# A change to a kernel

A Trainium2 kernel in raw Bass. Each change is traced through the code before it is run; then its result is given, and at the end why.

## The inputs

From the reference program:

~~~python
kernel_name = 'mk_xattn_ffn_d1_seqx_r2_272f84'
~~~

The reference program's inputs, by name, type and shape:

~~~text
x: float32 [2, 1024, 2048]
ctx_4096: float32 [2, 2048, 2048]
L0_xattn_x1_scale: float32 [1]
L0_xattn_x1_zp: float32 [1]
L0_xattn_x2_scale: float32 [1]
L0_xattn_x2_zp: float32 [1]
L0_ffn_W_base: float32 [2048, 2048]
L0_ffn_b_base: float32 [2048]
L0_ffn_W_router: float32 [8, 2048]
L0_ffn_lora_A: float32 [8, 16, 2048]
L0_ffn_lora_B: float32 [8, 2048, 16]
~~~

## The kernel

This version passes the check below. Parts that the changes do not touch are left out, as marked.

~~~python
import concourse.bass as bass
from concourse import mybir
from contextlib import ExitStack
FP32 = mybir.dt.float32
FP16 = mybir.dt.float16
I32 = mybir.dt.int32
U8 = mybir.dt.uint8
ALU = mybir.AluOpType
ACT = mybir.ActivationFunctionType
AX = mybir.AxisListType
P = 128
BATCH = 2
TOKENS = 1024
D = 2048
KT = D // P
JT = D // P
CH = 512
NC = TOKENS // CH
# ... lines 19 to 23 left out
RING = 4
NQ = 3
TT = TOKENS // P
E, R = 8, 16
AR = E * R + E
AR1 = AR + 1
# ... lines 30 to 33 left out
HALF = KT // 2
PAIRS = KT // 2
STEPS = BATCH * JT
GROUPS = [[0, 1, 2]] + [[n] for n in range(3, JT)] + [[JT, JT + 1]] + [[n] for n in range(JT + 2, STEPS)]
# ... lines 38 to 40 left out
ROWS = BATCH * TT
EXPONENT = 0x7F800000
def xattn_ffn(nc, x, xT, ctx, s1, z1, s2, z2, w_t, w_n, bias, ar, b_t, outT):
    es = ExitStack()
    with es:
# ... lines 46 to 51 left out
        def place(name, shape, dtype, offset):
            return nc.alloc_sbuf_tensor_at(name, shape, dtype, offset=offset)
        def small(name, shape, dtype=FP32):
# ... lines 55 to 57 left out
            return place(name, shape, dtype, take(name, n * (2 if dtype == FP16 else 4)))
        XB = [take(f"xb{b}", JT * 2 * TOKENS * 2) for b in range(BATCH)]
        Q = take("q", KT * QW * 2)
        C = take("c", 2 * KT * P * 4)
        CR = take("cr", NQ * KT * P * 2)
        CU = take("cu", KT * P)
        ACC = take("acc", TOKENS * 4)
        XT = take("xt", 3 * TOKENS * 4)
        x2p = [place(f"x2p{b}", [P, JT, 2, TOKENS], FP16, XB[b]) for b in range(BATCH)]
        q1T = [place("q1T0", [P, KT, QW], FP16, XB[1]), place("q1T1", [P, KT, QW], FP16, Q)]
        ROW_AT = [XB[0], XB[1] + KT * QW * 2]
        ROW_SLOTS = [7, 2]
        rows = [[place(f"rows{b}_{s}", [P, D], FP32, ROW_AT[b] + s * D * 4) for s in range(ROW_SLOTS[b])] for b in range(BATCH)]
        q1u = [[place(f"q1u{b}_{s}", [P, D], U8, ROW_AT[b] + ROW_SLOTS[b] * D * 4 + s * D) for s in range(2)] for b in range(BATCH)]
        q1w = [[place(f"q1w{b}_{s}", [P, D // 2], FP16, ROW_AT[b] + ROW_SLOTS[b] * D * 4 + s * D) for s in range(2)] for b in range(BATCH)]
        ar_f = place("ar_f", [P, KT, AR], FP32, ROW_AT[1] + 2 * D * 4 + 2 * D)
        ctx_f = [place(f"ctx_f{s}", [P, KT * P], FP32, C + s * KT * P * 4) for s in range(2)]
        ctx_u = place("ctx_u", [P, KT * P], U8, CU)
        ctx_q = [place(f"ctx_q{s}", [P, KT, P], FP16, CR + s * KT * P * 2) for s in range(NQ)]
        xt = [place(f"xt{s}", [P, TOKENS], FP32, XT + s * TOKENS * 4) for s in range(3)]
        acc = place("acc", [P, TOKENS], FP32, ACC)
        ar_p = [small(f"ar_p{s}", [P, KT, AR1], FP16) for s in range(2)]
        w_p = [[place(f"w_p{s}_{h}", [P, KT, P], FP16, Q + (2 * s + h) * KT * P * 2) for h in range(2)] for s in range(2)]
        w_f = [place(f"w_f{s}", [P, HALF, P], FP32, Q + 4 * KT * P * 2 + s * HALF * P * 4) for s in range(2)]
        w_r = [place(f"w_r{s}", [P, D // 2], FP32, Q + 4 * KT * P * 2 + (2 + s) * HALF * P * 4) for s in range(2)]
        hwT = [place(f"hwT{h}", [P, BATCH * TOKENS], FP16, C + h * BATCH * TOKENS * 2) for h in range(2)]
        shiftB = place("shiftB", [P, BATCH * TOKENS], FP32, C + BATCH * TOKENS * 4)
        rstdB = place("rstdB", [P, BATCH * TOKENS], FP32, CR)
        meanB = place("meanB", [P, BATCH * TOKENS], FP32, CR + BATCH * TOKENS * 4)
# ... lines 87 to 92 stand in the diff
        b_f = [place(f"b_f{s}", [P, P], FP32, TAIL + s * P * 4) for s in range(2)]
        b_p = [[place(f"b_p{s}_{h}", [P, P], FP16, TAIL + 2 * P * 4 + (2 * s + h) * P * 2) for h in range(2)] for s in range(2)]
        ident16 = small("ident16", [P, P], FP16)
        identF = small("identF", [P, P])
        ones16 = small("ones16", [P, P], FP16)
# ... lines 98 to 100 left out
        mean1 = small("mean1", [P, BATCH * TT])
        std1 = small("std1", [P, BATCH * TT])
        lnt = small("lnt", [P, 2, 8])
        par = small("par", [P, 25])
        asum = small("asum", [P, AR])
        nat = small("nat", [P, 2, BATCH * TT])
        nv = small("nv", [P, BATCH, 8, TT])
        LATE = CR + 2 * BATCH * TOKENS * 4
        natT = place("natT", [3 * TT, BATCH, P], FP32, LATE)
        bnd = small("bnd", [P, TT])
        red = small("red", [P, 4])
        spread = small("spread", [P, 2 * P])
        colt = small("colt", [P, 2])
        lower = small("lower", [P, E, E])
        logit = place("logit", [P, TT, E], FP32, LATE + BATCH * P * 4)
        rank = place("rank", [P, TT, E], FP32, LATE + BATCH * P * 4 + TT * E * 4)
        ex = place("ex", [P, TT, E], FP32, LATE + BATCH * P * 4 + 2 * TT * E * 4)
        tile1 = small("tile1", [P, 2, TT])
        bias_s = small("bias_s", [P, JT])
# ... lines 120 to 123 left out
        h_max = small("h_max", [P, 2])
        h_exp = small("h_exp", [P, 2])
        hsc = small("hsc", [P, BATCH, 2])
# ... lines 127 to 137 left out
        pair = [es.enter_context(nc.psum_tensor(f"pair{i}", [P, 2 * CH], FP32)) for i in range(4)]
        bank = [pair[i // 2][:, (i % 2) * CH:(i % 2 + 1) * CH] for i in range(8)]
        scratch = nc.dram_tensor("scratch", [8, P], FP32, kind="Internal").ap()
        nat_rows = nc.dram_tensor("nat_rows", [BATCH, 3, TOKENS], FP32, kind="Internal").ap()
        def sem(name):
            return es.enter_context(nc.semaphore(name))
# ... lines 144 to 147 left out
        rows_landed = [[sem(f"rows_landed{b}_{s}") for s in range(ROW_SLOTS[b])] for b in range(BATCH)]
        ln_stat = sem("ln_stat")
        ln_newton = sem("ln_newton")
        ln_var = sem("ln_var")
        ln_std = sem("ln_std")
        ln_scale = sem("ln_scale")
        q1_bytes = sem("q1_bytes")
# ... lines 155 to 162 stand in the diff
        ctx_ready = sem("ctx_ready")
        col_ready = sem("col_ready")
        col_added = sem("col_added")
        xt_landed = [sem(f"xt_landed{s}") for s in range(3)]
        y_ready = sem("y_ready")
# ... lines 168 to 175 left out
        ar_max = sem("ar_max")
        ar_scaled = sem("ar_scaled")
        ar_hi = sem("ar_hi")
        ar_lo = sem("ar_lo")
        asum_ready = sem("asum_ready")
# ... lines 181 to 185 left out
        hw_ready = sem("hw_ready")
        hw_step = sem("hw_step")
        nat_prev = sem("nat_prev")
        b_step = sem("b_step")
        pool_step = sem("pool_step")
# ... lines 191 to 198 stand in the diff
        nat_turned = sem("nat_turned")
        nat_copied = sem("nat_copied")
        nat_out = sem("nat_out")
        spread_landed = [sem(f"spread_landed{b}") for b in range(BATCH)]
        wr_landed = [sem(f"wr_landed{s}") for s in range(2)]
# ... lines 204 to 214 left out
        g_taken = sem("g_taken")
# ... lines 216 to 219 left out
        H_BANKS = [[6, 0, 1], [2, 3, 4]]
        def h_tile(b, t):
            return bank[H_BANKS[b][t // 3]][:, (t % 3) * AR1:(t % 3 + 1) * AR1]
        def nat_bank(b):
            return bank[(7, 0)[b]]
# ... lines 225 to 231 stand in the diff
        @block.sync
        def _(sp):
            def load_rows(T):
                b = T // TT
                s, use = T % ROW_SLOTS[b], (T % TT) // ROW_SLOTS[b]
                if use:
                    sp.wait_ge(q1_bytes, T - ROW_SLOTS[b] + 1)
                sp.dma_start(rows[b][s][:, :], x[T, :, :]).then_inc(rows_landed[b][s], 16)
            def load_ctx(n):
                if n >= 2:
                    sp.wait_ge(ctx_bytes, n - 1)
                sp.dma_start(ctx_f[n % 2][:, :], ctx[n // JT, n % JT, :, :, :].rearrange("p k n -> p (k n)")).then_inc(ctx_landed[n % 2], 16)
            def load_xt(n):
                if n >= 3:
                    sp.wait_ge(sq_done, n - 2)
                    sp.wait_ge(lo_done, n - 2)
                b, j = n // JT, n % JT
                sp.dma_start(xt[n % 3][:, :], xT[j * P:(j + 1) * P, b * TOKENS:(b + 1) * TOKENS]).then_inc(xt_landed[n % 3], 16)
            load_rows(0)
            sp.wait_ge(par_landed, 16 * 4)
# ... lines 252 to 263 left out
            sp.dma_start(bias_s[:, :], bias).then_inc(par_landed, 16)
# ... lines 265 to 270 left out
            sp.dma_start(ar_f[:, :, :], ar).then_inc(ar_landed, 16)
# ... lines 272 to 277 left out
            def settle():
                sp.wait_ge(par_landed, 16 * 5)
            def load_w(j, before):
                for s in range(2):
                    if before is not None:
                        sp.wait_ge(w_summed, 2 * before - 1 + s)
                    settle()
                    sp.dma_start(w_r[s][:, :], w_n[bass.ds(j * P, P), s * (D // 2):(s + 1) * (D // 2)]).then_inc(wr_landed[s], 16)
                for s in range(2):
                    if before is not None:
                        sp.wait_ge(w_lo, 2 * before - 1 + s)
                    settle()
                    sp.dma_start(w_f[s][:, :, :],
                                 w_t[bass.ds(j, 1), :, s * HALF:(s + 1) * HALF, :].rearrange("a p k o -> (a p) k o")
                                 ).then_inc(wf_landed[s], 16)
            def load_b(j, slot, before):
                if before is not None:
                    sp.wait_ge(b_step, before)
                settle()
                sp.dma_start(b_f[slot][:, :], b_t[:, bass.ds(j * P, P)]).then_inc(b_landed[slot], 16)
            sp.wait_ge(y_ready, len(ORDER))
            load_w(0, None)
            sp.wait_ge(sq_done, STEPS - 2)
# ... lines 301 to 306 stand in the diff
                sp.wait_ge(nat_out, 16 * (b + 1))
                for m, dst in enumerate((rstdB, meanB, shiftB)):
                    sp.dma_start(dst[:, b * TOKENS:(b + 1) * TOKENS],
                                 nat_rows[b, m:m + 1, :].to_broadcast([P, TOKENS])).then_inc(spread_landed[b], 16)
            def store(j, n, c):
                sp.wait_ge(u_ready, n + 1)
                settle()
                sp.dma_start(outT[bass.ds(j * P, P), c * CH:(c + 1) * CH], u[c][:, :]).then_inc(stored[c], 16)
# ... lines 315 to 321 stand in the diff
                    for c in range(4):
# ... lines 323 to 329 stand in the diff
                second(i, False)
            second(JT // 2 - 1, True)
            for c in range(4):
                sp.wait_ge(stored[c], 16 * JT)
        @block.scalar
        def _(act):
            A = nc.scalar
            for i, src in enumerate((s1, z1, s2, z2)):
                act.dma_start(par[:, i:i + 1], src.rearrange("(a b) -> a b", a=1).to_broadcast([P, 1])).then_inc(par_landed, 16)
            act.wait_ge(ones_set, 1)
            A.activation(colt[:, 0:1], onesF[:, :], ACT.Sqrt)
            def ln_std_of(T):
                act.wait_ge(ln_var, T + 1)
                A.activation(std1[:, T:T + 1], lnt[:, T % 2, 0:1], ACT.Sqrt).then_inc(ln_std, 1)
# ... lines 344 to 351 left out
            def ln_copy(T):
                b, t = T // TT, T % TT
                act.wait_ge(q1_turned, T + 1)
                A.activation(q1T[b][:, :, t * P:(t + 1) * P].rearrange("p (m e) t -> p m e t", e=2),
                             bank[6].bitcast(U8).rearrange("p (m t e) -> p m e t", m=PAIRS, e=2),
                             ACT.Identity, bias=LO1).then_inc(q1T_copied, 1)
# ... lines 358 to 366 left out
            def hi_of(n):
                b, j = n // JT, n % JT
# ... lines 369 to 376 left out
            ln_std_of(0)
            act.wait_ge(par_step, 3)
            ln_bytes_of(0)
            ln_std_of(1)
            ln_copy(0)
            ctx_bytes_of(0)
            for T in range(1, TT):
                if T + 1 < TT:
                    ln_std_of(T + 1)
                ln_bytes_of(T)
                if T >= 2:
                    ln_copy(T - 1)
                if T in (3, 5):
# ... lines 390 to 398 stand in the diff
                sq_of(n)
                if n + 4 < STEPS:
                    ctx_bytes_of(n + 4)
                if n % 2 == 0 and T < ROWS:
                    ln_bytes_of(T)
                if n % 2 and T < ROWS:
                    ln_copy(T)
                if n == JT + 7:
                    act.wait_ge(ar_scaled, 1)
                    A.activation(ar_p[0][:, :, 0:AR], ar_f[:, :, :], ACT.Copy, scale=asc[:, 0:1]).then_inc(ar_hi, 1)
            def w_sums(j):
                for s in range(2):
                    act.wait_ge(wr_landed[s], 16 * (j + 1))
                    act.wait_ge(w_step, 4 * j + 1 + s)
                    A.activation(w_r[s][:, :], w_r[s][:, :], ACT.Copy, accum_out=wst[:, s, 1:2]).then_inc(w_summed, 1)
# ... lines 414 to 419 left out
            w_sums(0)
            w_high(0, 0)
            for b in range(BATCH):
                act.wait_ge(nat_step, 4 * b + 3)
                A.activation(nv[:, b, 2, :], nv[:, b, 1, :], ACT.Sqrt).then_inc(nat_std, 1)
                act.wait_ge(route_step, 14 * b + 10)
# ... lines 426 to 432 stand in the diff
                    j = 2 * i + jj + 1
                    w_sums(j + 1)
                    act.wait_ge(g_ready, 4 * j)
                    w_high(j + 1, jj)
        @block.vector
        def _(dve):
            V = nc.vector
            def ln_stats_of(T):
                b, s = T // TT, T % 2
                row = rows[b][T % ROW_SLOTS[b]]
                dve.wait_ge(rows_landed[b][T % ROW_SLOTS[b]], 16 * ((T % TT) // ROW_SLOTS[b] + 1))
                for q in range(4):
                    ins = V.bn_stats(stats[s][:, q, :], row[:, q * 512:(q + 1) * 512])
                ins.then_inc(ln_stat, 1)
                if T >= 2:
                    dve.wait_ge(q1_bytes, T - 1)
                dve.wait_ge(ln_stat, 2 * T + 1)
                V.memset(lnt[:, s, 7:8], 0.0)
                V.bn_aggr(mv[s][:, :], stats[s][:, :, :].rearrange("p a m -> p (a m)")).then_inc(ln_stat, 1)
                dve.wait_ge(ln_stat, 2 * T + 2)
                V.tensor_copy(mean1[:, T:T + 1], mv[s][:, 0:1])
                V.tensor_scalar(lnt[:, s, 0:1], mv[s][:, 1:2], EPS, None, ALU.add).then_inc(ln_var, 1)
            def ln_scale_of(T):
                s = T % 2
                dve.wait_ge(ln_std, T + 1)
                V.reciprocal(lnt[:, s, 1:2], std1[:, T:T + 1]).then_inc(ln_newton, 1)
                dve.wait_ge(ln_newton, 3 * T + 1)
                V.tensor_scalar(lnt[:, s, 2:3], lnt[:, s, 1:2], lnt[:, s, 1:2], lnt[:, s, 0:1], ALU.mult, ALU.mult).then_inc(ln_newton, 1)
                dve.wait_ge(ln_newton, 3 * T + 2)
                V.tensor_scalar(lnt[:, s, 3:4], lnt[:, s, 2:3], -0.5, 1.5, ALU.mult, ALU.add).then_inc(ln_newton, 1)
                dve.wait_ge(ln_newton, 3 * T + 3)
                V.scalar_tensor_tensor(lnt[:, s, 4:5], lnt[:, s, 3:4], lnt[:, s, 1:2], IS1, ALU.mult, ALU.mult)
                V.scalar_tensor_tensor(lnt[:, s, 6:7], lnt[:, s, 3:4], lnt[:, s, 1:2], NIS1, ALU.mult, ALU.mult).then_inc(ln_shift, 1)
                dve.wait_ge(ln_shift, T + 1)
                V.scalar_tensor_tensor(lnt[:, s, 5:6], mv[s][:, 0:1], lnt[:, s, 6:7], Z1, ALU.mult, ALU.add).then_inc(ln_scale, 1)
            def bound(b):
                m = mean1[:, b * TT:(b + 1) * TT]
                v = 6 * b
                V.scalar_tensor_tensor(bnd[:, :], m, -1.0, m, ALU.mult, ALU.max).then_inc(bound_step, 1)
                dve.wait_ge(bound_step, v + 1)
                V.scalar_tensor_tensor(bnd[:, :], std1[:, b * TT:(b + 1) * TT], SQRT_D, bnd[:, :], ALU.mult, ALU.add).then_inc(bound_step, 1)
                dve.wait_ge(bound_step, v + 2)
# ... lines 475 to 483 stand in the diff
                V.reciprocal(red[:, 3:4], red[:, 2:3])
                V.tensor_scalar(xs[:, b, 1:2], red[:, 2:3], 2.0 ** -14, None, ALU.mult).then_inc(nat_prev, 1)
                dve.wait_ge(nat_prev, b + 1)
                V.tensor_scalar(xs[:, b, 0:1], red[:, 3:4], 2.0 ** 14, None, ALU.mult).then_inc(xscale_ready, 1)
# ... lines 488 to 492 left out
            def take_y(n, c):
# ... lines 494 to 499 left out
                if c == NCH - 1:
                    if n >= 2:
                        dve.wait_ge(col_added, n - 1)
                    V.tensor_scalar(colt[:, n % 2:n % 2 + 1], bank[at % RING][:, WIDTH[c]:WIDTH[c] + 1], ND1S, None, ALU.mult).then_inc(col_ready, 1)
                t = slice(c * W3, c * W3 + WIDTH[c])
                V.scalar_tensor_tensor(xt[n % 3][:, t], bank[at % RING][:, 0:WIDTH[c]], S12, xt[n % 3][:, t], ALU.mult, ALU.add).then_inc(y_taken, 1)
            def lo_of(n):
                b, j = n // JT, n % JT
# ... lines 508 to 510 left out
            def acc_of(n):
                b, j = n // JT, n % JT
# ... lines 513 to 521 left out
            V.memset(ones16[:, :], 1.0).then_inc(ones_set, 1)
            ln_stats_of(0)
# ... lines 524 to 535 left out
            V.tensor_copy(ident16[:, :], identF[:, :])
            V.tensor_scalar(LO2, C2, -1.0, None, ALU.mult).then_inc(par_step, 1)
            dve.wait_ge(par_step, 3)
            ln_scale_of(0)
            ln_stats_of(1)
            for b in range(BATCH):
# ... lines 542 to 562 left out
            for T in range(2, TT):
                ln_stats_of(T)
# ... lines 565 to 568 left out
                ln_scale_of(T - 1)
            take_y(1, 0)
            ln_scale_of(TT - 1)
            bound(0)
            def ar_bound():
                V.memset(ar_p[0][:, :, AR:AR1], 1.0)
                V.memset(ar_p[1][:, :, AR:AR1], 0.0)
                dve.wait_ge(ar_landed, 16)
# ... lines 577 to 585 stand in the diff
                V.reciprocal(red[:, 3:4], red[:, 2:3])
                V.tensor_scalar(asc[:, 1:2], red[:, 2:3], 2.0 ** -14, None, ALU.mult).then_inc(ar_max, 1)
                dve.wait_ge(ar_max, 5)
                V.tensor_scalar(asc[:, 0:1], red[:, 3:4], 2.0 ** 14, None, ALU.mult).then_inc(ar_scaled, 1)
            def ar_low():
# ... lines 591 to 610 stand in the diff
            for n in range(3, STEPS):
                T = TT + n // 2
                if n == JT + 1:
                    take_y(n, 1)
                    xscale(1)
# ... lines 616 to 624 left out
                if n % 2 and T < ROWS:
                    ln_scale_of(T)
                lo_of(n - 1)
                if n == JT:
# ... lines 629 to 632 left out
                if n % 2 == 0 and T < ROWS:
                    ln_stats_of(T)
                if n == JT - 1:
                    bound(1)
                if n == JT:
# ... lines 638 to 640 left out
                if n == JT + 4:
                    ar_bound()
                if n == JT + 6:
                    ar_scale()
                if n == JT + 8:
# ... lines 646 to 648 left out
            def w_bound_of(j, slot):
                for s in range(2):
                    dve.wait_ge(wr_landed[s], 16 * (j + 1))
                    V.tensor_reduce(wst[:, s, 0:1], w_r[s][:, :], AX.X, ALU.max, apply_absolute_value=True).then_inc(w_step, 1)
                dve.wait_ge(b_landed[slot], 8 * (j + 2 - slot))
                V.tensor_reduce(wst[:, 0, 2:3], b_f[slot][:, :], AX.X, ALU.max, apply_absolute_value=True).then_inc(b_step, 1)
                dve.wait_ge(w_step, 4 * j + 2)
                dve.wait_ge(b_step, 4 * j + 1)
                V.tensor_scalar(w_max[:, 0:1], wst[:, 0, 0:1], wst[:, 1, 0:1], 1e-30, ALU.max, ALU.max)
                V.tensor_scalar(w_max[:, 1:2], wst[:, 0, 2:3], 1e-30, None, ALU.max).then_inc(w_bound, 1)
                dve.wait_ge(w_summed, 2 * j + 2)
                V.tensor_scalar(wst[:, slot, 6:7], wst[:, 0, 1:2], wst[:, 1, 1:2], -1.0, ALU.add, ALU.mult)
            def w_scale_of(j, slot):
                dve.wait_ge(w_in, 16 * (j + 1))
                V.tensor_reduce(w_exp[:, 0, :], spread[:, :].rearrange("p (q a) -> p a q", a=2), AX.X, ALU.max).then_inc(w_step, 1)
                dve.wait_ge(w_step, 4 * j + 3)
                V.tensor_scalar(w_exp[:, 0, :].bitcast(I32), w_exp[:, 0, :].bitcast(I32), EXPONENT, None, ALU.bitwise_and).then_inc(w_step, 1)
                dve.wait_ge(w_step, 4 * j + 4)
                V.reciprocal(w_exp[:, 1, :], w_exp[:, 0, :])
                V.tensor_scalar(wsc[:, slot, 1, :], w_exp[:, 0, :], 2.0 ** -14, None, ALU.mult).then_inc(b_step, 1)
                dve.wait_ge(b_step, 4 * j + 2)
                V.tensor_scalar(wsc[:, slot, 0, :], w_exp[:, 1, :], 2.0 ** 14, None, ALU.mult).then_inc(w_scaled, 1)
                dve.wait_ge(w_scaled, j + 1)
                V.tensor_scalar(b_p[slot][0][:, :], b_f[slot][:, :], wsc[:, slot, 0, 1:2], None, ALU.mult).then_inc(b_step, 1)
                dve.wait_ge(b_step, 4 * j + 3)
                V.scalar_tensor_tensor(b_p[slot][1][:, :], b_f[slot][:, :], wsc[:, slot, 0, 1:2], b_p[slot][0][:, :],
                                       ALU.mult, ALU.subtract).then_inc(b_step, 1)
            def w_low(j, slot):
                for s in range(2):
                    dve.wait_ge(w_hi, 2 * j + s + 1)
                    V.scalar_tensor_tensor(w_p[slot][1][:, s * HALF:(s + 1) * HALF, :].rearrange("p k o -> p (k o)"),
                                           w_f[s][:, :, :].rearrange("p k o -> p (k o)"), wsc[:, slot, 0, 0:1],
# ... lines 681 to 693 stand in the diff
                dve.wait_ge(h_ready, (b + 1) * TT)
                for q, n in enumerate(H_BANKS[b]):
                    t0, t1 = 3 * q, min(3 * q + 3, TT)
                    V.tensor_scalar(nv[:, b, MEAN, t0:t1],
                                    bank[n][:, 0:(t1 - t0) * AR1].rearrange("p (t r) -> p t r", r=AR1)[:, :, AR],
# ... lines 699 to 722 left out
                V.memset(red[:, 2:3], 0.0).then_inc(nat_ready, 1)
            def route(b):
                w = 14 * b
                for t in range(TT):
                    h = h_tile(b, t)
                    if t == 0 and b > 0:
                        dve.wait_ge(h_turned, NC * b)
                    V.scalar_tensor_tensor(cent[:, t, :, :].rearrange("p e r -> p (e r)"), asum[:, 0:E * R],
                                           nv[:, b, NSM, t:t + 1], h[:, 0:E * R], ALU.mult, ALU.add)
                    V.scalar_tensor_tensor(logit[:, t, :], asum[:, E * R:AR],
                                           nv[:, b, NSM, t:t + 1], h[:, E * R:AR], ALU.mult, ALU.add)
                V.memset(red[:, 0:1], 0.0).then_inc(route_step, 1)
                dve.wait_ge(route_step, w + 6)
                V.tensor_tensor(logit[:, :, :], logit[:, :, :],
                                tile1[:, 0, :].unsqueeze(2).to_broadcast([P, TT, E]), ALU.mult).then_inc(route_step, 1)
                dve.wait_ge(route_step, w + 7)
                other = logit[:, :, :].unsqueeze(2).to_broadcast([P, TT, E, E])
                own = logit[:, :, :].unsqueeze(3).to_broadcast([P, TT, E, E])
                V.tensor_tensor(gt[:, :, :, :], other, own, ALU.is_gt)
                V.tensor_tensor(eq[:, :, :, :], other, own, ALU.is_equal)
                V.tensor_reduce(tile1[:, 1, :], logit[:, :, :], AX.X, ALU.max).then_inc(route_step, 1)
                dve.wait_ge(route_step, w + 8)
                V.tensor_tensor(eq[:, :, :, :], eq[:, :, :, :], lower[:, :, :].unsqueeze(1).to_broadcast([P, TT, E, E]), ALU.mult).then_inc(route_step, 1)
                dve.wait_ge(route_step, w + 9)
                V.tensor_tensor(gt[:, :, :, :], gt[:, :, :, :], eq[:, :, :, :], ALU.add)
                V.tensor_tensor(logit[:, :, :], logit[:, :, :],
                                tile1[:, 1, :].unsqueeze(2).to_broadcast([P, TT, E]), ALU.subtract).then_inc(route_step, 1)
                dve.wait_ge(route_step, w + 10)
                V.tensor_reduce(rank[:, :, :], gt[:, :, :, :], AX.X, ALU.add)
                dve.wait_ge(route_exp, b + 1)
                V.memset(red[:, 0:1], 0.0).then_inc(route_step, 1)
# ... lines 754 to 757 left out
                V.tensor_reduce(tile1[:, 0, :], ex[:, :, :], AX.X, ALU.add).then_inc(route_step, 1)
# ... lines 759 to 763 left out
                V.tensor_tensor(ex[:, :, :], ex[:, :, :], tile1[:, 1, :].unsqueeze(2).to_broadcast([P, TT, E]), ALU.mult).then_inc(hw_step, 1)
                dve.wait_ge(hw_step, 2 * b + 2)
                for t in range(TT):
                    ins = V.tensor_tensor(cent[:, t, :, :], cent[:, t, :, :], ex[:, t, :].unsqueeze(2).to_broadcast([P, E, R]), ALU.mult)
                ins.then_inc(hw_ready, 1)
            def h_bound_of(b):
# ... lines 770 to 788 stand in the diff
                    n = NC * b + c
                    dve.wait_ge(h_turned, n + 1)
                    V.tensor_scalar(hwT[0][:, t], h_turned_bank(b, c)[:, :], hsc[:, b, 0:1], None, ALU.mult).then_inc(h_split, 1)
                    dve.wait_ge(h_split, 2 * n + 1)
                    V.scalar_tensor_tensor(hwT[1][:, t], h_turned_bank(b, c)[:, :], hsc[:, b, 0:1], hwT[0][:, t],
                                           ALU.mult, ALU.subtract).then_inc(h_split, 1)
# ... lines 795 to 800 stand in the diff
            route(1)
            h_bound_of(1)
            def out_of(n, j, c, slot, stored_at, first_time):
                b, cc = c // NC, c % NC
                t = slice(c * CH, (c + 1) * CH)
                src = x2p[b][:, bass.ds(j, 1), :, cc * CH:(cc + 1) * CH]
                if stored_at is not None:
                    dve.wait_ge(stored[c], stored_at)
                if first_time:
# ... lines 810 to 818 left out
                V.scalar_tensor_tensor(sq[:, :], base_bank(c)[:, :], wsc[:, slot, 1, 0:1], sq[:, :], ALU.mult, ALU.add).then_inc(g_taken, 1)
                dve.wait_ge(g_taken, n + 1)
                V.tensor_tensor(sq[:, :], sq[:, :], rstdB[:, t], ALU.mult).then_inc(g_step, 1)
                dve.wait_ge(g_step, 2 * n + 2)
                dve.wait_ge(u_step, 3 * n + 3)
                V.scalar_tensor_tensor(u[c][:, :], sq[:, :], bias_s[:, bass.ds(j, 1)], u[c][:, :], ALU.add, ALU.add).then_inc(u_ready, 1)
            def second_j(j, jj, prep, first_time):
                s_at = None if first_time else 16 * j
# ... lines 827 to 836 stand in the diff
                    w_low(j + 1, 1 - jj)
                out_of(4 * j + 2, j, 2, jj, s_at, first_time)
                out_of(4 * j + 3, j, 3, jj, s_at, first_time)
            second_j(0, 0, True, True)
            with dve.Fori(0, JT // 2 - 1) as i:
                for jj in range(2):
                    second_j(2 * i + 1 + jj, 1 - jj, True, False)
            second_j(JT - 1, 1, False, False)
        @block.gpsimd
        def _(pool):
            G = nc.gpsimd
            G.memset(identF[:, :], 1.0).then_inc(pool_step, 1)
            pool.wait_ge(pool_step, 1)
            G.affine_select(out=identF[:, :], in_=identF[:, :], pattern=[[-1, P]], compare_op=ALU.is_equal, fill=0.0,
# ... lines 851 to 854 left out
                            base=0, channel_multiplier=0).then_inc(const_ready, 1)
            def roundtrip(src, done, value, row, out_sem, in_sem, count):
                a = src.shape[1]
                pool.wait_ge(done, value)
# ... lines 859 to 872 stand in the diff
            pe.wait_ge(par_step, 3)
            def turn(T):
                b = T // TT
                pe.wait_ge(q1_bytes, T + 1)
                if T >= 1:
                    pe.wait_ge(q1T_copied, T)
                dst = bank[6].bitcast(FP16)
                for m in range(PAIRS):
                    ins = M.transpose(dst[:, m * P:(m + 1) * P], q1w[b][T % 2][:, m * P:(m + 1) * P], ident16[:, :])
                ins.then_inc(q1_turned, 1)
            def row_sum(T):
                b, t = T // TT, T % TT
                pe.wait_ge(q1T_copied, T + 1)
                for k in range(KT):
                    ins = M.matmul(bank[7][:, T:T + 1], q1T[b][:, k, t * P:(t + 1) * P], ones16[:, 0:1], start=(k == 0), stop=(k == KT - 1))
                return ins
            def chunk(n, c):
                b, at = n // JT, POS[n, c]
                if c == 0:
                    pe.wait_ge(ctx_ready, n + 1)
                pe.wait_ge(q1T_copied, b * TT + NEED[c])
                if at >= RING:
                    pe.wait_ge(y_taken, at - RING + 1)
                for k in range(KT):
                    ins = M.matmul(bank[at % RING][:, 0:W3], ctx_q[n % NQ][:, k, :], q1T[b][:, k, c * W3:(c + 1) * W3],
                                   start=(k == 0), stop=(k == KT - 1))
                ins.then_inc(y_ready, 1)
            def stat_sums(b):
                pe.wait_ge(acc_done, (b + 1) * JT)
                for t in range(TT):
# ... lines 903 to 908 stand in the diff
                    row_sum(T - 1)
                if T == 3:
                    chunk(0, 0)
                if T == 5:
# ... lines 913 to 918 stand in the diff
            chunk(2, 1)
            pe.wait_ge(par_step, 8)
            for n in range(3):
                chunk(n, 2)
            for n in range(3, STEPS):
                m = (n - 2) // 2
                if n == JT:
                    chunk(n, 0)
                    chunk(n + 1, 0)
                    turn(TT + m)
                    chunk(n, 1)
# ... lines 930 to 935 stand in the diff
                    row_sum(TT + m)
                    continue
                chunk(n, 0)
                if n == 3:
                    turn(TT)
                chunk(n, 1)
                if n % 2 == 0 and m < TT:
# ... lines 943 to 956 stand in the diff
                    for q, (xh, ah) in enumerate(((0, 0), (1, 0), (0, 1))):
                        for k in range(KT):
# ... lines 959 to 1002 stand in the diff
            base_tile(0, 0, True)
            base_tile(1, 1, False)
            with pe.Fori(1, JT // 2) as i:
                base_tile(2 * i, 0, False)
                base_tile(2 * i + 1, 1, False)
def kernel(**inputs):
# ... lines 1009 to 1013 left out
    x = g["x"].reshape(BATCH * TT, P, D)
    W = g["L0_ffn_W_base"]
    arrays = {
        "x": x,
        "xT": g["x"].reshape(-1, D).T,
        "ctx": g["ctx_4096"].reshape(BATCH, KT, P, JT, P).transpose(0, 3, 2, 1, 4),
        "s1": g["L0_xattn_x1_scale"], "z1": g["L0_xattn_x1_zp"],
        "s2": g["L0_xattn_x2_scale"], "z2": g["L0_xattn_x2_zp"],
        "w_t": W.reshape(JT, P, KT, P).transpose(0, 3, 2, 1),
        "w_n": W,
        "bias": g["L0_ffn_b_base"].reshape(JT, P).T,
        "ar": np.concatenate([g["L0_ffn_lora_A"].reshape(E * R, D), g["L0_ffn_W_router"]]).reshape(AR, KT, P).transpose(2, 1, 0),
# ... lines 1026 to 1033 left out
    args.append(nc.dram_tensor("outT", (D, BATCH * TOKENS), mb.dt.float32, kind="ExternalOutput").ap())
# ... lines 1035 to 1037 left out
    return np.ascontiguousarray(outT.T).reshape(BATCH, TOKENS, D)
~~~

## The check

Each version is built for the chip and then run in the instruction-level simulator with its race detector on. The run must end, and the outputs must be finite and agree with the reference within bounds. A version can fail by a data race, a semaphore race, a deadlock, NaN or inf, wrong values, a read of memory that it has not written, or a refusal by the build. The simulator fills memory that was never written with NaN and refuses most reads of bytes that still belong to an earlier tile. The race detector takes semaphore waits and drains, with what follows from them, as order. Queue order serves between TensorE's matmuls and transposes, except in the row-tile case below; on another engine it does not order a compute instruction's write after an earlier compute instruction's read, whatever the distance. It also counts as data races, when nothing orders them, two engines on one PSUM bank and 32-partition quadrant, reads included; two matmuls from different row tiles of one tiling mode into one bank and quadrant; and two Pool instructions in which different Q7 cores both read or both write the same 16 partitions, the cores being counted from each operand's start partition. A wait on an engine's compute instruction covers its earlier compute instructions. Most reads of SBUF or PSUM bytes last written under another tensor's name are refused, padding included.

## Change 1, to the kernel above

~~~diff
--- before.py
+++ after.py
@@ -87,6 +87,7 @@
         gt = place("gt", [P, TT, E, E], FP32, XT)
         eq = place("eq", [P, TT, E, E], FP32, XT + CH * 4)
         cent = place("cent", [P, TT, E, R], FP32, XT + 2 * CH * 4)
+        h_wide = place("h_wide", [P, P], FP32, XT + CH * 4)
         u = [place(f"u{s}", [P, CH], FP32, XT + s * CH * 4) for s in range(4)]
         sq = place("sq", [P, CH], FP32, XT + 4 * CH * 4)
         TAIL = XT + 5 * CH * 4
@@ -155,8 +156,8 @@
         q1_turned = sem("q1_turned")
         q1T_copied = sem("q1T_copied")
         bound_step = sem("bound_step")
-        bound_out = sem("bound_out")
-        bound_in = sem("bound_in")
+        bound_wide = sem("bound_wide")
+        bound_turned = sem("bound_turned")
         xscale_ready = sem("xscale_ready")
         ctx_landed = [sem(f"ctx_landed{s}") for s in range(2)]
         ctx_bytes = sem("ctx_bytes")
@@ -191,8 +192,7 @@
         nat_ready = sem("nat_ready")
         h_step = sem("h_step")
         h_bound = sem("h_bound")
-        h_out = sem("h_out")
-        h_in = sem("h_in")
+        h_spread = sem("h_spread")
         h_turned = sem("h_turned")
         h_split = sem("h_split")
         g_step = sem("g_step")
@@ -225,7 +225,11 @@
         def h_turned_bank(b, c):
             return bank[(6, 0)[c] if b == 0 else (2, 3)[c]]
         def base_bank(c):
-            return bank[(5, 7)[c % 2]]
+            return bank[(5, 7, 6, 0)[c]]
+        def bound_bank(i):
+            return bank[(4, 6, 6)[i]][:, 0:P]
+        def h_bound_bank(b):
+            return bank[(1, 0)[b]][:, 3 * P:4 * P]
         def lora_bank(c):
             return bank[(1, 4)[c % 2]]
         block = es.enter_context(nc.Block())
@@ -301,6 +305,7 @@
             sp.wait_ge(lo_done, STEPS - 2)
             load_b(0, 0, None)
             load_b(1, 1, None)
+            load_w(1, 1)
             def spread_rows(b):
                 sp.wait_ge(nat_copied, b + 1)
                 sp.dma_start(nat_rows[b].rearrange("m (t p) -> (m t) p", p=P), natT[:, b, :]).then_inc(nat_out, 16)
@@ -315,7 +320,7 @@
             def second(i, last):
                 for jj in range(2):
                     j = 2 * i + jj
-                    if not (last and jj == 1):
+                    if not (last and jj == 1) and not (isinstance(j, int) and j == 0):
                         load_w(j + 1, j + 1)
                     if isinstance(j, int) and j == 0:
                         spread_rows(1)
@@ -323,7 +328,6 @@
                         store(j, 4 * j + c, c)
                     if not last:
                         load_b(j + 2, jj, 4 * j + 4)
-            sp.wait_ge(h_in, 16)
             spread_rows(0)
             second(0, False)
             with sp.Fori(1, JT // 2 - 1) as i:
@@ -390,9 +394,11 @@
                     ctx_bytes_of(T // 2)
             ln_copy(TT - 1)
             ctx_bytes_of(3)
+            ln_std_of(TT)
+            ln_std_of(TT + 1)
             for n in range(STEPS):
                 T = TT + n // 2
-                if n % 2 == 0 and T < ROWS:
+                if n % 2 == 0 and n >= 4 and T < ROWS:
                     ln_std_of(T)
                 col_add_of(n)
                 hi_of(n)
@@ -426,7 +432,8 @@
                 A.activation(ex[:, :, :], logit[:, :, :], ACT.Exp).then_inc(route_exp, 1)
                 act.wait_ge(nat_turned, b + 1)
                 A.activation(natT[:, b, :], nat_bank(b)[0:3 * TT, 0:P], ACT.Copy).then_inc(nat_copied, 1)
-            w_sums(1)
+                if b == 0:
+                    w_sums(1)
             w_high(1, 1)
             with act.Fori(0, JT // 2 - 1) as i:
                 for jj in range(2):
@@ -475,9 +482,11 @@
                 V.tensor_reduce(red[:, 0:1], bnd[:, :], AX.X, ALU.max).then_inc(bound_step, 1)
                 dve.wait_ge(bound_step, v + 3)
                 V.tensor_scalar(red[:, 1:2], red[:, 0:1], YB, 1e-30, ALU.add, ALU.max).then_inc(bound_step, 1)
+                dve.wait_ge(bound_step, v + 4)
+                V.tensor_copy(spread[:, 0:P], red[:, 1:2].to_broadcast([P, P])).then_inc(bound_wide, 1)
             def xscale(b):
-                dve.wait_ge(bound_in, 16 * (b + 1))
-                V.tensor_reduce(red[:, 2:3], spread[:, 0:P], AX.X, ALU.max).then_inc(bound_step, 1)
+                dve.wait_ge(bound_turned, b + 1)
+                V.tensor_reduce(red[:, 2:3], bound_bank(b), AX.X, ALU.max).then_inc(bound_step, 1)
                 dve.wait_ge(bound_step, 6 * b + 5)
                 V.tensor_scalar(red[:, 2:3].bitcast(I32), red[:, 2:3].bitcast(I32), EXPONENT, None, ALU.bitwise_and).then_inc(bound_step, 1)
                 dve.wait_ge(bound_step, 6 * b + 6)
@@ -577,9 +586,11 @@
                 V.tensor_reduce(red[:, 0:1], ar_f[:, :, :], AX.XY, ALU.max, apply_absolute_value=True).then_inc(ar_max, 1)
                 dve.wait_ge(ar_max, 1)
                 V.tensor_scalar(red[:, 1:2], red[:, 0:1], 1e-30, None, ALU.max).then_inc(ar_max, 1)
+                dve.wait_ge(ar_max, 2)
+                V.tensor_copy(spread[:, 0:P], red[:, 1:2].to_broadcast([P, P])).then_inc(bound_wide, 1)
             def ar_scale():
-                dve.wait_ge(bound_in, 16 * 3)
-                V.tensor_reduce(red[:, 2:3], spread[:, 0:P], AX.X, ALU.max).then_inc(ar_max, 1)
+                dve.wait_ge(bound_turned, 3)
+                V.tensor_reduce(red[:, 2:3], bound_bank(2), AX.X, ALU.max).then_inc(ar_max, 1)
                 dve.wait_ge(ar_max, 3)
                 V.tensor_scalar(red[:, 2:3].bitcast(I32), red[:, 2:3].bitcast(I32), EXPONENT, None, ALU.bitwise_and).then_inc(ar_max, 1)
                 dve.wait_ge(ar_max, 4)
@@ -591,20 +602,20 @@
                 dve.wait_ge(ar_hi, 1)
                 V.scalar_tensor_tensor(ar_p[1][:, :, 0:AR], ar_f[:, :, :], asc[:, 0:1],
                                        ar_p[0][:, :, 0:AR], ALU.mult, ALU.subtract).then_inc(ar_lo, 1)
+            ln_stats_of(TT)
             take_y(0, 1)
+            xscale(0)
             take_y(2, 0)
+            ln_stats_of(TT + 1)
             take_y(1, 1)
-            xscale(0)
-            ln_stats_of(TT)
+            ln_scale_of(TT)
             take_y(2, 1)
             take_y(0, 2)
             ctx_ready_of(3)
-            ln_scale_of(TT)
             take_y(1, 2)
             ctx_ready_of(4)
             lo_of(0)
             take_y(2, 2)
-            ln_stats_of(TT + 1)
             acc_of(0)
             lo_of(1)
             acc_of(1)
@@ -681,13 +692,13 @@
                                            w_p[slot][0][:, s * HALF:(s + 1) * HALF, :].rearrange("p k o -> p (k o)"),
                                            ALU.mult, ALU.subtract).then_inc(w_lo, 1)
             w_bound_of(0, 0)
-            w_scale_of(0, 0)
-            w_low(0, 0)
             dve.wait_ge(asum_ready, 1)
             dve.wait_ge(stat_ready, BATCH)
             V.tensor_copy(asum[:, :], bank[7][:, 64:64 + AR])
             V.tensor_copy(nat[:, :, :].rearrange("p a g -> p (a g)"), bank[7][:, 0:2 * BATCH * TT]).then_inc(nat_prev, 1)
             dve.wait_ge(nat_prev, 3)
+            w_scale_of(0, 0)
+            w_low(0, 0)
             def natural(b):
                 g = slice(b * TT, (b + 1) * TT)
                 v = 4 * b - 1
@@ -770,19 +781,21 @@
                 dve.wait_ge(hw_ready, b + 1)
                 V.tensor_reduce(h_max[:, 0:1], cent[:, :, :, :].rearrange("p t e r -> p (t e r)"), AX.X, ALU.max,
                                 apply_absolute_value=True).then_inc(h_step, 1)
-                dve.wait_ge(h_step, 5 * b + 1)
-                V.tensor_scalar(h_max[:, 1:2], h_max[:, 0:1], 1e-30, None, ALU.max).then_inc(h_bound, 1)
+                dve.wait_ge(h_step, 6 * b + 1)
+                V.tensor_scalar(h_max[:, 1:2], h_max[:, 0:1], 1e-30, None, ALU.max).then_inc(h_step, 1)
+                dve.wait_ge(h_step, 6 * b + 2)
+                V.tensor_copy(h_wide[:, :], h_max[:, 1:2].to_broadcast([P, P])).then_inc(h_bound, 1)
             def h_scale_of(b):
-                dve.wait_ge(h_in, 16 * (b + 1))
-                V.tensor_reduce(h_exp[:, 0:1], spread[:, 0:P], AX.X, ALU.max).then_inc(h_step, 1)
-                dve.wait_ge(h_step, 5 * b + 2)
+                dve.wait_ge(h_spread, b + 1)
+                V.tensor_reduce(h_exp[:, 0:1], h_bound_bank(b), AX.X, ALU.max).then_inc(h_step, 1)
+                dve.wait_ge(h_step, 6 * b + 3)
                 V.tensor_scalar(h_exp[:, 0:1].bitcast(I32), h_exp[:, 0:1].bitcast(I32), EXPONENT, None, ALU.bitwise_and).then_inc(h_step, 1)
-                dve.wait_ge(h_step, 5 * b + 3)
+                dve.wait_ge(h_step, 6 * b + 4)
                 V.reciprocal(h_exp[:, 1:2], h_exp[:, 0:1])
                 V.tensor_scalar(hsc[:, b, 1:2], h_exp[:, 0:1], 2.0 ** -14, None, ALU.mult).then_inc(h_step, 1)
-                dve.wait_ge(h_step, 5 * b + 4)
+                dve.wait_ge(h_step, 6 * b + 5)
                 V.tensor_scalar(hsc[:, b, 0:1], h_exp[:, 1:2], 2.0 ** 14, None, ALU.mult).then_inc(h_step, 1)
-                dve.wait_ge(h_step, 5 * b + 5)
+                dve.wait_ge(h_step, 6 * b + 6)
             def h_split_of(b):
                 for c in range(NC):
                     t = slice((NC * b + c) * CH, (NC * b + c + 1) * CH)
@@ -795,6 +808,7 @@
             natural(0)
             route(0)
             h_bound_of(0)
+            w_bound_of(1, 1)
             h_scale_of(0)
             h_split_of(0)
             natural(1)
@@ -827,10 +841,9 @@
                 out_of(4 * j, j, 0, jj, s_at, first_time)
                 if first_time:
                     h_scale_of(1)
-                if prep:
+                    h_split_of(1)
+                elif prep:
                     w_bound_of(j + 1, 1 - jj)
-                if first_time:
-                    h_split_of(1)
                 out_of(4 * j + 1, j, 1, jj, s_at, first_time)
                 if prep:
                     w_scale_of(j + 1, 1 - jj)
@@ -859,14 +872,8 @@
                 pool.dma_start(scratch[row:row + a, :].rearrange("r p -> (r p)").rearrange("(p a) -> p a", a=a), src).then_inc(out_sem, 16)
                 pool.wait_ge(out_sem, count)
                 pool.dma_start(spread[:, 0:a * P], scratch[row:row + a, :].rearrange("r p -> (r p)").rearrange("(o q) -> o q", o=1).to_broadcast([P, a * P])).then_inc(in_sem, 16)
-            roundtrip(red[:, 1:2], bound_step, 4, 0, bound_out, bound_in, 16)
-            roundtrip(red[:, 1:2], bound_step, 10, 1, bound_out, bound_in, 32)
-            roundtrip(red[:, 1:2], ar_max, 2, 2, bound_out, bound_in, 48)
             for j in range(JT):
                 roundtrip(w_max[:, :], w_bound, j + 1, 4, w_out, w_in, 16 * (j + 1))
-                if j == 0:
-                    for b in range(BATCH):
-                        roundtrip(h_max[:, 1:2], h_bound, b + 1, 3, h_out, h_in, 16 * (b + 1))
         @block.tensor
         def _(pe):
             M = nc.tensor
@@ -903,6 +910,15 @@
                     g = BATCH * TT + b * TT + t
                     ins = M.matmul(bank[7][:, g:g + 1], acc[:, t * P:(t + 1) * P], onesF[:, 0:1], start=True, stop=True)
                 ins.then_inc(stat_ready, 1)
+            def lora_sums():
+                pe.wait_ge(ar_lo, 1)
+                for h in range(2):
+                    for k in range(KT):
+                        ins = M.matmul(bank[7][:, 64:64 + AR], ones16[:, :], ar_p[h][:, k, 0:AR], start=(h == 0 and k == 0), stop=(h == 1 and k == KT - 1))
+                ins.then_inc(asum_ready, 1)
+            def turn_bound(i):
+                pe.wait_ge(bound_wide, i + 1)
+                M.transpose(bound_bank(i), spread[:, 0:P], identF[:, :]).then_inc(bound_turned, 1)
             for T in range(TT):
                 turn(T)
                 if T >= 1:
@@ -913,6 +929,7 @@
                     chunk(1, 0)
                 if T == 6:
                     chunk(0, 1)
+                    turn_bound(0)
             chunk(2, 0)
             chunk(1, 1)
             row_sum(TT - 1)
@@ -930,6 +947,8 @@
                     continue
                 if n == JT + 1:
                     chunk(n, 1)
+                    pe.wait_ge(q1T_copied, ROWS)
+                    turn_bound(1)
                     stat_sums(0)
                     chunk(n - 1, 2)
                     chunk(n, 2)
@@ -943,14 +962,33 @@
                     turn(TT + m)
                 if n % 2 and m < TT:
                     row_sum(TT + m)
+                if n == JT + 5:
+                    turn_bound(2)
+                if n == JT + 10:
+                    lora_sums()
                 chunk(n, 2)
             def turn_nat(b):
                 pe.wait_ge(nat_ready, b + 1)
                 M.transpose(nat_bank(b)[0:3 * TT, 0:P], nv[:, b, RSX:SH + 1, :].rearrange("p m t -> p (m t)"), identF[:, :]).then_inc(nat_turned, 1)
+            def turn_h(b):
+                pe.wait_ge(hw_ready, b + 1)
+                for c in range(NC):
+                    for q in range(4):
+                        ins = M.transpose(h_turned_bank(b, c)[:, q * P:(q + 1) * P], cent[:, 4 * c + q, :, :].rearrange("p e r -> p (e r)"), identF[:, :])
+                    ins.then_inc(h_turned, 1)
+            def turn_h_bound(b):
+                pe.wait_ge(h_bound, b + 1)
+                M.transpose(h_bound_bank(b), h_wide[:, :], identF[:, :]).then_inc(h_spread, 1)
             def h_products(b):
                 for t in range(TT):
-                    if b == 1 and t == TT // 2:
+                    if b == 0 and t == 2:
+                        stat_sums(1)
+                    if b == 1 and t == 2:
                         turn_nat(0)
+                    if b == 1 and t == 5:
+                        turn_h(0)
+                    if b == 1 and t == 6:
+                        turn_h_bound(0)
                     if b == 0 and t == 3:
                         pe.wait_ge(y_taken, len(ORDER))
                         pe.wait_ge(col_ready, STEPS)
@@ -959,44 +997,34 @@
                             ins = M.matmul(h_tile(b, t), x2p[b][:, k, xh, t * P:(t + 1) * P], ar_p[ah][:, k, :],
                                            start=(k == 0 and q == 0), stop=(k == KT - 1 and q == 2))
                     ins.then_inc(h_ready, 1)
-            pe.wait_ge(ar_lo, 1)
             h_products(0)
-            for h in range(2):
-                for k in range(KT):
-                    ins = M.matmul(bank[7][:, 64:64 + AR], ones16[:, :], ar_p[h][:, k, 0:AR], start=(h == 0 and k == 0), stop=(h == 1 and k == KT - 1))
-            ins.then_inc(asum_ready, 1)
-            stat_sums(1)
             pe.wait_ge(lo_done, STEPS)
             h_products(1)
-            def turn_h(b):
-                pe.wait_ge(hw_ready, b + 1)
-                if b == 0:
-                    pe.wait_ge(nat_copied, 1)
-                for c in range(NC):
-                    for q in range(4):
-                        ins = M.transpose(h_turned_bank(b, c)[:, q * P:(q + 1) * P], cent[:, 4 * c + q, :, :].rearrange("p e r -> p (e r)"), identF[:, :])
-                    ins.then_inc(h_turned, 1)
-            turn_h(0)
             def base_tile(j, slot, first_time):
                 pe.wait_ge(w_lo, 2 * j + 2)
                 pe.wait_ge(b_step, 4 * j + 4)
                 for c in range(4):
                     b, t = c // NC, slice((c % NC) * CH, (c % NC + 1) * CH)
-                    if first_time and c % NC == 0:
-                        if b:
-                            turn_h(b)
+                    dst = base_bank(c)[:, :]
                     if first_time and c == 1:
                         turn_nat(1)
-                    dst = base_bank(c)[:, :]
-                    if not (first_time and c < 2):
-                        pe.wait_ge(g_taken, 4 * j + c - 1)
+                    if first_time and c == 2:
+                        turn_h(1)
+                        turn_h_bound(1)
+                    if first_time and c == 3:
+                        pe.wait_ge(nat_copied, 2)
+                        pe.wait_ge(h_split, 2 * NC + 1)
+                    if not first_time:
+                        pe.wait_ge(g_taken, 4 * j + c - 3)
                     for k in range(KT):
                         for q, (wh, xh) in enumerate(((0, 0), (0, 1), (1, 0))):
                             M.matmul(dst, w_p[slot][wh][:, k, :], x2p[b][:, k, xh, t], start=(k == 0 and q == 0), stop=(k == KT - 1 and q == 2))
+                    if first_time and c % NC == 0:
+                        pe.wait_ge(h_split, 2 * NC * (b + 1))
                     if first_time and c == 1:
                         pe.wait_ge(hw_ready, 2)
-                    if first_time and c % NC == 0:
-                        pe.wait_ge(h_split, 2 * NC * (b + 1))
+                    if not (first_time and c < 2):
+                        pe.wait_ge(g_taken, 4 * j + c - 1)
                     for q, (bh, hh) in enumerate(((0, 0), (0, 1), (1, 0))):
                         ins = M.matmul(lora_bank(c)[:, :], b_p[slot][bh][:, :], hwT[hh][:, c * CH:(c + 1) * CH], start=(q == 0), stop=(q == 2))
                     ins.then_inc(g_ready, 1)
~~~

### Trace

1. Hunks in the diff's order.
   - `h_wide` [P,P] FP32 is placed at `XT + CH * 4`, on the bytes of `eq` and `u[1]`.
   - Semaphores `bound_out/in` become `bound_wide/turned`; `h_out/in` become `h_spread`.
   - `base_bank` becomes banks 5, 7, 6, 0. `bound_bank` is 4, 6, 6. `h_bound_bank` is bank 1 for b=0 and bank 0 for b=1, columns 384:512.
   - SP issues `load_w(1, 1)` early, skips it in `second(0)`, and drops the `h_in` wait.
   - ACT moves `ln_std_of(8)` and `ln_std_of(9)` ahead, and runs `w_sums(1)` inside b == 0.
   - DVE writes bounds wide into `spread`, reduces from PSUM, reorders the LN and take_y lines, moves `w_scale_of(0,0)`/`w_low(0,0)`, renumbers `h_step`, moves `w_bound_of(1,1)` up, and puts `h_split_of(1)` next to `h_scale_of(1)`.
   - Pool loses four kinds of roundtrip.
   - PE gains `lora_sums`, `turn_bound` and `turn_h_bound`, moves `turn_h`, `turn_nat` and `stat_sums(1)`, and changes the waits of `base_tile`.

2. Value of the new bound. `spread[p, q] = red[p, 1]`; the transpose gives out[i, j] = red[j], and the max along the free axis is the max over partitions. Operands are FP32 with `identF`, the output is PSUM, and DVE reads one PSUM input: legal. `identF` precedes DVE's copy into `ident16`, and PE waits `par_step` 3 after it.

3. Does `turn_bound(0)` at T == 6 deadlock? It waits `bound_wide` 1, so DVE must finish `ln_scale_of(7)` and `bound(0)`. That needs `ln_std` 8 from ACT's trip T=6, whose `ln_var` 8 comes from `ln_stats_of(7)`, which waits `q1_bytes` 6. `take_y(1, 0)` needs `chunk(1, 0)`, issued at T == 5. `turn(6)` is already issued. Nothing printed needs PE past T == 6; lines 565 to 568 are left out.

4. ACT now blocks on `ln_std_of(9)` before n=0. DVE reaches `ln_stats_of(9)` after `take_y(0,1)`, `xscale(0)`, `take_y(2,0)`. `take_y(2,0)` needs `turn(7)` and `row_sum(6)`; ACT gave `q1_bytes` 8 and `ln_copy(6)` before. `ctx_ready_of(4)` needs ACT's n=0 trip, and that trip needs from DVE only `ctx_ready_of(3)`, `take_y(0,2)` and earlier work. No cycle is seen. Slot 1 of `lnt` and `mv`, used last by T=7, is ordered by `q1_bytes` 8.

5. Counts.
   - `bound_step`: 4 in `bound` plus 2 in `xscale`, 6 per batch; `v + 4` is right for v = 0 and 6.
   - `ar_max`: 2 then 3.
   - `h_step`: 2 plus 4, so waits 6b+1 to 6b+6 fit.
   - `bound_wide` reaches 3 at `ar_bound`.
   - `w_step` after j=0 is 4; `w_bound_of(1,1)` makes 5 and 6, which ACT's `4 * j + 1 + s` expects. `b_step` 5 likewise.

6. `spread` and bank 6. `bound(1)` overwrites `spread` after `xscale(0)` waited `bound_turned` 1; `ar_bound` follows `xscale(1)`. Pool's first roundtrip waits `w_bound` 1, later on DVE than `ar_scale`. `turn_bound(1)` into bank 6 stands after `pe.wait_ge(q1T_copied, ROWS)`, so ACT's last read of bank 6 is done. `h_products(0)` writes bank 6 after `lora_sums` waited `ar_lo` 1, which covers `ar_scale`'s read. That also replaces the removed wait.

7. `load_w(1, 1)` waits `w_summed` 1, 2 and `w_lo` 1, 2, all from j=0. DVE's `w_bound_of(1,1)` waits `w_summed` 4, which ACT gives after `nat_copied` 1, which needs `turn_nat(0)` at t == 2 of `h_products(1)`; PE needs only `nat_ready` 1 there. It proceeds.

8. `h_wide` against its aliases. For b=0 it is written after `eq` was last read; `route(1)` rewrites `eq` only after `h_scale_of(0)` waited `h_spread` 1. For b=1, `u[1]` is written in `out_of(1)`, after `h_spread` 2. Both close.

9. The dropped `nat_copied, 1`: is bank 7 still free of ACT when base tile c=1 writes it? PE first does `turn_nat(1)`, waiting `nat_ready` 2. DVE raised that after `w_bound_of(1,1)` waited `w_summed` 4, an ACT increment after the copy of bank 7. Covered.

10. Bank 1 for `turn_h_bound(0)`: `h_tile(0, 6..7)` uses columns 0:274, the transpose 384:512. `h_bound` 1 covers DVE's reads in `route(0)`. Lora c=0 into bank 1 follows `h_split` 4, after DVE's read of the bound.

11. Bank 0 in the first `base_tile`, by hand.
    - c=0: base into 5, wait `h_split` 4, lora into 1.
    - c=1: `turn_nat(1)` writes `nat_bank(1)` = bank 0, partitions 0:24, and increments `nat_turned` to 2. ACT then runs `A.activation(natT[:, b, :], nat_bank(b)[0:3 * TT, 0:P], ACT.Copy).then_inc(nat_copied, 1)`, a read of bank 0, quadrant 0. PE goes on with base into 7, wait `hw_ready` 2, lora into 4.
    - c=2: `turn_h(1)` waits `hw_ready` 2, writing banks 2 and 3. `turn_h_bound(1)` waits `h_bound` 2 and writes `bank[0][:, 384:512]` on all 128 partitions.
    - c=3: only here stands `pe.wait_ge(nat_copied, 2)`.

12. Does any wait before `turn_h_bound(1)` imply ACT's copy? `hw_ready` 2 and `h_bound` 2 come from DVE. In `route(1)` DVE waits `route_exp` 2; on ACT that Exp is issued before the wait on `nat_turned` 2 and the copy. A wait on an engine's compute instruction covers its earlier compute instructions, not later ones. `w_lo` 2, `b_step` 4, `nat_ready` 2 and `h_split` 4 are older still. Queue order on PE orders the two transposes, but says nothing of ACT. Lines 754 to 757 and 759 to 763 of `route` are left out; no printed line shows a wait on `nat_copied` by DVE.

13. Do different columns save it? The Trainium skill's PSUM page states that two engines on one bank and 32-partition quadrant collide even at disjoint columns, reads included. Quadrant 0 is in both accesses. Further, `h_scale_of(1)` on DVE reads the same bank after `h_spread` 2 with no order against ACT's copy either.

14. Remaining places. Steady trips: base waits `4 * j + c - 3`, the previous tile's same bank; lora waits `4 * j + c - 1`, two chunks back. Both fit four and two banks. At c=3, `h_split` 5 covers `h_scale_of(1)`'s read of bank 0. DVE can serve `h_split` 8 at c=2, since `turn_h(1)` and `turn_h_bound(1)` precede that wait and `out_of(0)` needs only c=0.

15. Weighing: counts, aliases and progress hold. The one fault is the PE write of `h_bound_bank(1)` into bank 0, unordered with ACT's read of `nat_bank(1)`; the wait that would order them comes one chunk later. Forecast: the race detector should report a PSUM bank conflict on bank 0. The residual doubt is a hidden wait in the lines left out.

Verdict before the run: it fails with a data race (chance of passing: 9 in 100).

### Result

The version failed with a data race.

~~~text
PsumBankConflict: PSUM bank conflict (core 0): PE WRITE(pair0) and the earlier Activation READ(pair0) both use PSUM bank 0, partitions 0-31, and nothing orders them: the earlier instruction is Activation instruction #194 and engine PE is only synchronized with Activation instructions through #193.
Prior Instruction I-1080 : ACT Activation wait:S[nat_turned]>=2 out=[dt.float32@natT_126_set+128:[[256, 24], [1, 128]]] in=[dt.float32@pair0_set:[[1024, 24], [1, 128]], 0, 1, 0] func=ActivationFunctionType.Copy  update:S[nat_copied]++1
Current Instruction I-6247 :  PE Matmult wait:S[h_bound]>=2 out=[dt.float32@pair0_set+384:[[1024, 128], [1, 128]]] in=[dt.float32@identF_112_set:[[128, 128], [1, 128]], dt.float32@h_wide_99_set:[[128, 128], [1, 128]]] start_tensor_calc=True stop_tensor_calc=True is_transpose=True tile_size=(128, 128) tile_position=(0, 0)  update:S[h_spread]++1
~~~

## Trying a fix

Steps 11 to 13 found this fault: PE's I-6247, waiting `h_bound` 2, is `turn_h_bound(1)`, and Activation's I-1080 (#194) is the bank-0 copy after `nat_turned` 2. PE knows ACT only through #193, so `nat_copied` 2 must be waited before that transpose.

~~~diff
--- before.py
+++ after.py
@@ -1011,7 +1011,7 @@
                     if first_time and c == 2:
                         turn_h(1)
+                        pe.wait_ge(nat_copied, 2)
                         turn_h_bound(1)
                     if first_time and c == 3:
-                        pe.wait_ge(nat_copied, 2)
                         pe.wait_ge(h_split, 2 * NC + 1)
                     if not first_time:
~~~

`nat_copied` 2 now orders ACT's copy before `turn_h_bound(1)`, and through `h_spread` 2 before DVE's read in `h_scale_of(1)`. No deadlock: the copy needs `nat_turned` 2, raised at c == 1, and the Exp that `route(1)` releases. The base matmuls at c == 3 stay covered by PE's earlier wait. No count or space changes; the remaining risk is a later fault hidden by this one. Chance of passing: 86 in 100.

The patched version passed the check.

The run confirms the order that the moved `pe.wait_ge(nat_copied, 2)` gives; the patched version was not run on a chip. It cures the fault: the wait now stands before the write to bank 0, and nothing else changes. It gives up the overlap of ACT's copy with `turn_h_bound(1)` and the base matmuls of c == 2.

## Why change 1 failed

The deciding rule, on the Trainium skill's PSUM page, goes by bank and 32-partition quadrant, so free columns of a bank give no protection from an engine that still reads it.

In the kernel before the change nothing printed writes bank 0 after `turn_nat(1)`: the base used banks 5 and 7.

By the PSUM page a chip raises PSUM_COLLISION if the two accesses overlap in time, and the reader mostly gets wrong data. Whether they would overlap was not tried on a chip.

The trace in hindsight. The forecast before the first run was right, and steps 11 to 13 decided it. The open doubt was a hidden wait in the left-out part of `route`; the message settles it, since PE is synchronized with ACT only through #193. Steps 3 and 4 rest partly on left-out lines; the patched version shares those parts and ran to the end, so their orders do not deadlock in the simulator. Step 13's further pair, DVE's read in `h_scale_of(1)` against ACT's copy, is by the printed lines unordered in the failing version, and is ordered in the patched version through `nat_copied` and then `h_spread`.

To carry over. When a change adds an access to a PSUM bank, in free columns too, list every other engine that reads or writes that bank and quadrant. Check that its accesses are ordered with the new one. For an earlier access, a wait that covers it, directly or through another engine's increment, must stand before the new access, not only before a later one.
